# A change to a kernel

A Trainium2 kernel in raw Bass. Each change is traced through the code before it is run; then its result is given, and at the end why.

## The inputs

From the reference program:

~~~python
kernel_name = 'mk_sandwich_d1_jaxref_r8_a56e11'
_drawn_inputs = setup_inputs
def setup_inputs(seed: int=0):
    np.random.seed(seed)
    _w = jnp.asarray
    def _L0_attn_setup():
        import jax, jax.numpy as jnp
        import numpy as np
        DIM = 128
        BATCH = 4
        SEQ = 512
        key = jax.random.key(seed)
        ks = jax.random.split(key, 5)
        s = 1.0 / np.sqrt(DIM)
        x = jax.random.normal(ks[0], (BATCH, SEQ, DIM), dtype=jnp.float32)
        W_in = jax.random.uniform(ks[1], (DIM, DIM), jnp.float32, -s, s)
        b_in = jax.random.uniform(ks[2], (DIM,), jnp.float32, -s, s)
        W_out = jax.random.uniform(ks[3], (DIM, DIM), jnp.float32, -s, s)
        b_out = jax.random.uniform(ks[4], (DIM,), jnp.float32, -s, s)
        decay = jnp.float32(0.25)
        mix = jnp.float32(0.5)
        return {'x': x, 'W_in': W_in, 'b_in': b_in, 'W_out': W_out, 'b_out': b_out, 'decay': decay, 'mix': mix}
    _L0_attn_in = _L0_attn_setup()
    def _L0_ffn_setup():
        import jax, jax.numpy as jnp
        import numpy as np
        E = 8
        TOPK = 2
        D = 128
        F = 512
        B, S = (2, 64)
        def _gmm(x, W, expert_onehot):
            return jnp.einsum('te,td,edf->tf', expert_onehot, x, W)
        key = jax.random.key(seed)
        k1, k2, k3, k4, k5 = jax.random.split(key, 5)
        scale_d = 1.0 / np.sqrt(D)
        scale_f = 1.0 / np.sqrt(F)
        return {'inputs': jax.random.normal(k1, (B, S, D), jnp.float32), 'gate_kernel': jax.random.normal(k2, (D, E), jnp.float32) * scale_d, 'w0': jax.random.normal(k3, (E, D, F), jnp.float32) * scale_d, 'w1': jax.random.normal(k4, (E, D, F), jnp.float32) * scale_d, 'wo': jax.random.normal(k5, (E, F, D), jnp.float32) * scale_f}
    _L0_ffn_in = _L0_ffn_setup()
    _d = {'L0_attn_x': _L0_attn_in['x'], 'L0_attn_W_in': _L0_attn_in['W_in'], 'L0_attn_b_in': _L0_attn_in['b_in'], 'L0_attn_W_out': _L0_attn_in['W_out'], 'L0_attn_b_out': _L0_attn_in['b_out'], 'L0_attn_decay': _L0_attn_in['decay'], 'L0_attn_mix': _L0_attn_in['mix'], 'L0_ffn_gate_kernel': _L0_ffn_in['gate_kernel'], 'L0_ffn_w0': _L0_ffn_in['w0'], 'L0_ffn_w1': _L0_ffn_in['w1'], 'L0_ffn_wo': _L0_ffn_in['wo']}
    _x0 = _d['L0_attn_x']
    _d['L0_attn_x'] = jax.random.normal(jax.random.fold_in(jax.random.key(seed), 1), (8, 512, 128), dtype=_x0.dtype)
    del _x0
    return _d
def setup_inputs(seed=0):
    import zlib
    import numpy as np
    out = dict(_drawn_inputs(seed))
    spreads = {}
    factors = {}
    for name, (base, spread) in spreads.items():
        noise = np.random.default_rng([zlib.crc32(name.encode()), seed]).standard_normal(out[name].shape)
        drawn = base * np.exp(spread * noise) if base else spread * noise
        out[name] = jnp.asarray(drawn.astype(out[name].dtype))
    for name, factor in factors.items():
        out[name] = (out[name] * factor).astype(out[name].dtype)
    return out
~~~

## The kernel

This version passes the check below. Parts that the changes do not touch are left out, as marked.

~~~python
from contextlib import ExitStack
import concourse.bass as bass
from concourse import mybir
F32 = mybir.dt.float32
F32R = mybir.dt.float32r
BF16 = mybir.dt.bfloat16
I32 = mybir.dt.int32
U32 = mybir.dt.uint32
ALU = mybir.AluOpType
ACT = mybir.ActivationFunctionType
AX = mybir.AxisListType
P = 128
B, S, D = 8, 512, 128
E, F, K = 8, 512, 2
T = B * S
G = S // P
FC = F // P
EPS = 1e-5
REGION = T + P
ROW = D + 2
UNROLL = 8
TILES = -(-(T * K // P + E - 1) // UNROLL) * UNROLL
SPARE = TILES - T * K // P
NO_PAIR = 2 * K * T
WCOLS = E * F
W_CHUNKS = WCOLS // D
BIAS_ROWS = 96
Y_SLOTS = 4
def sandwich_kernel(nc, x_in, w_in_in, b_in_in, w_out_in, b_out_in, decay_in, mix_in,
                    gate_in, w0_in, w1_in, wo_in, out):
    ctx = ExitStack()
    with ctx:
        def sb(name, shape, dt=F32):
            return ctx.enter_context(nc.sbuf_tensor("sb_" + name, shape, dt))
        def sem(name):
            return ctx.enter_context(nc.semaphore(name))
        def pair(name, shape, dt=F32):
            return [sb(f"{name}{n}", shape, dt) for n in range(2)]
        expert_rows = nc.dram_tensor("expert_rows", [E * REGION + SPARE * P, ROW], F32)
        pair_rows = nc.dram_tensor("pair_rows", [T * K, D], F32)
# ... lines 41 to 46 left out
        w_inT = sb("w_inT", [P, D])
        w_outT = sb("w_outT", [P, D])
# ... lines 49 to 54 left out
        b_parts = sb("b_parts", [BIAS_ROWS, D], BF16)
# ... lines 56 to 58 left out
        decay_row = sb("decay_row", [P, S])
        ident = sb("ident", [P, P])
        ones_f = sb("ones_f", [P, P])
        ones_b = sb("ones_b", [P, P], BF16)
        before_b = sb("before_b", [P, P], BF16)
        eps = sb("eps", [P, 1])
        expert_i = sb("expert_i", [P, E], I32)
        expert_f = sb("expert_f", [P, E])
        region_f = sb("region_f", [P, E])
        token2_i = sb("token2_i", [P, B * G], I32)
        token2_f = sb("token2_f", [P, B * G])
        tile_i = sb("tile_i", [P, TILES], I32)
        tile_f = sb("tile_f", [P, TILES])
# ... lines 72 to 78 left out
        mixed, hidden, xn1_flat, shifted = (early[:, n * S:(n + 1) * S] for n in range(4))
        xn1 = xn1_flat.rearrange("p (j d) -> p j d", j=G)
        states = sb("states", [P, S])
        normed2 = sb("normed2", [P, G, D])
        row = pair("row", [P, G, ROW])
        xn2T = sb("xn2T", [P, S])
# ... lines 85 to 92 left out
        logit_gap = sb("logit_gap", [P, B * G])
        weight = sb("weight", [P, K, B * G])
        denom = sb("denom", [P, B * G])
        weight0_square = sb("weight0_square", [P, B * G])
# ... lines 97 to 115 left out
        silu = [w_raw[:, n * F:(n + 1) * F] for n in (0, 1)]
# ... lines 117 to 120 left out
        moe, normed4 = ([w_raw[:, 2 * WCOLS + n * G * D:2 * WCOLS + (n + 1) * G * D].rearrange(
            "p (j d) -> p j d", j=G) for n in ns] for ns in ((4, 5), (6, 7)))
        scaled_var = pair("scaled_var", [P, G])
        inv4 = pair("inv4_", [P, G])
        stats4, mv4 = pair("stats4_", [P, G, 6]), pair("mv4_", [P, G, 2])
        sd4, rs4, nm4 = pair("sd4_", [P, G]), pair("rs4_", [P, G]), pair("nm4_", [P, G])
        bank = [ctx.enter_context(nc.psum_tensor(f"bank{n}", [P, 512], F32)) for n in range(8)]
        p_xn1T, p_hidden, p_attn, p_xn2T, p_gate, p_rank = bank[:6]
# ... lines 129 to 131 left out
        s_small, s_bias_in = sem("small_in"), sem("bias_in")
        s_w_in = [sem("w0_in"), sem("w1_in"), sem("wo_in")]
        s_w_hi, s_w01_lo, s_wo_lo = sem("w_hi"), sem("w0_w1_lo"), sem("wo_lo")
        s_pool_const, s_pool_step, s_const = sem("pool_const"), sem("pool_step"), sem("const")
        s_wT_ps, s_wT = sem("wT_ps"), sem("wT")
# ... lines 137 to 143 left out
        s_exp = sem("exp")
# ... lines 145 to 152 left out
        def wait(eng, s, value):
            if not (isinstance(value, int) and value <= 0):
                eng.wait_ge(s, value)
        def wait_apart(eng, s, value):
            eng.wait_ge(s, value).then_inc(s_apart, 1)
        def in_range(n, count):
            return not isinstance(n, int) or 0 <= n < count
        def rounds_of_a(eng, a_round):
            for i in (-1, 0, 1):
                a_round(i, i % 2)
            with eng.Fori(2, B - 3, 2) as i:
                for r in (0, 1):
                    a_round(i + r, r)
            for i in range(B - 2, B + 2):
                a_round(i, i % 2)
        def rounds_of_d(eng, a_round):
            for i in (0, 1, 2):
                a_round(i, i % 2)
            with eng.Fori(3, B - 2, 2) as i:
                for r in (0, 1):
                    a_round(i + r, 1 - r)
            for i in (B - 1, B):
                a_round(i, i % 2)
        def rounds_of_tiles(eng, a_round):
            for k in range(UNROLL):
                a_round(0, k)
            with eng.Fori(UNROLL, TILES - UNROLL + 1, UNROLL) as base:
                for r in range(UNROLL):
                    a_round(base, r)
            for k in range(3):
                a_round(TILES, k)
        def x_tile(b):
            return lambda j: x[:, bass.ds(b * G + j, 1), :].rearrange("p o d -> p (o d)")
        def tiles_of(t, b):
            return t[:, bass.ds(b * G, G)]
        def pad_experts(eng, first_expert):
            eng.wait_ge(s_b, 2)
            for e in range(first_expert, E, 2):
                first = eng.value_load(pad_start_i[0:1, e:e + 1], min_val=e * REGION,
                                       max_val=e * REGION + T)
                eng.dma_start(expert_rows[bass.ds(first, P), :], pad_row[:]).then_inc(s_pads, 16)
        block = ctx.enter_context(nc.Block())
        @block.sync
        def _(sp):
            tokens = x_in.rearrange("b (j p) d -> p (b j) d", p=P)
            sp.dma_start(x[:, 0:G], tokens[:, 0:G]).then_inc(s_x0, 16)
            sp.dma_start(gate[:], gate_in).then_inc(s_small, 16)
            sp.dma_start(b_rows[:], b_out_in.rearrange("(o n) -> o n", o=1).broadcast_to(
                [BIAS_ROWS, D])).then_inc(s_bias_in, 16)
            sp.dma_start(x[:, G:2 * G], tokens[:, G:2 * G]).then_inc(s_x1, 16)
            sp.dma_start(x[:, 2 * G:], tokens[:, 2 * G:]).then_inc(s_x2, 16)
            sp.wait_ge(s_small, 16 * 6)
            for n, w in enumerate((w0_in, w1_in)):
                sp.dma_start(w_raw[:, n * WCOLS:(n + 1) * WCOLS].rearrange(
                    "p (e f) -> p e f", e=E), w.rearrange("e d f -> d e f")
                             ).then_inc(s_w_in[n], 16)
            sp.dma_start(w_raw[:, 2 * WCOLS:].rearrange("p (e c n) -> p e c n", e=E, c=FC),
                         wo_in.rearrange("e (c p) n -> p e c n", p=P)).then_inc(s_w_in[2], 16)
            pad_experts(sp, 0)
            sp.wait_ge(s_table, 1)
            def first_row(t):
                return sp.value_load(tile_row_i[0:1, bass.ds(t, 1)], min_val=0,
                                     max_val=E * REGION + (SPARE - 1) * P)
            def load_tile(first, r):
                sp.dma_start(taken_rows[r][:],
                             expert_rows[bass.ds(first, P), :]).then_inc(s_rows_in[r], 16)
            ahead = [first_row(r) for r in range(4)]
            sp.wait_ge(s_pads, 16 * E)
            sp.wait_ge(s_sent[0], 16 * K * G * (B // 2))
            sp.wait_ge(s_sent[1], 16 * K * G * (B // 2) + 16 * SPARE)
            for r in range(UNROLL):
                load_tile(ahead[r] if r < len(ahead) else first_row(r), r)
            with sp.Fori(UNROLL, TILES - UNROLL + 1, UNROLL) as base:
                for r in range(UNROLL):
                    sp.wait_ge(c["y"], base + (r - UNROLL + 1))
                    load_tile(first_row(base + r), r)
            for n in range(Y_SLOTS):
                sp.wait_ge(s_y_sent[n], 16 * (TILES // Y_SLOTS))
            pairs = pair_rows[:].rearrange("(b j p k) d -> b p j k d", b=B, p=P, k=K)
            def load_pairs(b, par):
# ... lines 233 to 267 left out
            def a_round(i, par):
                b = i - 2
                if in_range(b, B):
                    wait_apart(pool, a["place"], b + 1)
                    for j in range(G):
                        for k in range(K):
                            pool.indirect_dma_start(
                                expert_rows[:, :],
                                bass.IndirectOffsetOnAxis(ap=place[par][:, k, j:j + 1], axis=0),
                                row[par][:, j, :], None).then_inc(s_sent[par], 16)
            rounds_of_a(pool, a_round)
            def c_round(base, r):
                t = base + (r - 3)
                if in_range(t, TILES):
                    slot = (r - 3) % Y_SLOTS
                    wait_apart(pool, c["y"], t + 1)
                    pool.indirect_dma_start(
                        pair_rows[:, :], bass.IndirectOffsetOnAxis(ap=y_pair[slot][:, 0:1], axis=0),
                        y_rows[slot][:], None, bounds_check=T * K - 1,
                        oob_is_err=False).then_inc(s_y_sent[slot], 16)
# ... lines 288 to 307 left out
        def _(act):
            for to, of in ((decay, decay_in), (mix, mix_in)):
                act.dma_start(to[:], of.rearrange("(o n) -> o n", o=1).broadcast_to(
                    [P, 1])).then_inc(s_small, 16)
            act.dma_start(w_in[:], w_in_in).then_inc(s_small, 16)
            act.dma_start(w_out[:], w_out_in).then_inc(s_small, 16)
            act.dma_start(b_in[:], b_in_in.rearrange("(p o) -> p o", o=1)).then_inc(s_small, 16)
            act.wait_ge(s_const, 1)
            def root(sd, mv, b, name_in, name_out):
                act.wait_ge(a[name_in], b + 1)
                act.activation(sd[:], mv[:, :, 1], ACT.Sqrt, bias=eps[:]).then_inc(a[name_out], 1)
            def normalise(to, of, rs, nm, s_done):
                for j in range(G):
                    last = act.activation(to(j), of(j), ACT.Identity, scale=rs[:, j:j + 1],
                                          bias=nm[:, j:j + 1])
                last.then_inc(s_done, 1)
            def a_round(i, par):
                now, one, two, nxt = i, i - 1, i - 2, i + 1
                p1 = 1 - par
                if in_range(two, B):
                    act.wait_ge(a["xn2T_ps"], two + 1)
                    act.activation(xn2T[:], p_xn2T[:], ACT.Copy).then_inc(a["xn2T"], 1)
                if in_range(one, B):
                    root(sd2[p1], mv2[p1], one, "mv2", "sd2")
                    act.wait_ge(a["nm2"], one + 1)
                    normalise(lambda j: normed2[:, j, :],
                              lambda j: p_attn[:, j * D:(j + 1) * D], rs2[p1], nm2[p1],
                              a["normed2"])
                if in_range(now, B):
                    act.wait_ge(a["hidden_ps"], now + 1)
                    act.activation(hidden, p_hidden[:], ACT.Relu,
                                   bias=b_in[:]).then_inc(a["hidden"], 1)
                if in_range(nxt, B):
                    root(sd1[p1], mv1[p1], nxt, "mv1", "sd1")
                    act.wait_ge(a["nm1"], nxt + 1)
                    normalise(lambda j: xn1[:, j, :], x_tile(nxt), rs1[p1], nm1[p1],
                              a["xn1"])
                if in_range(one, B):
                    root(sd3[p1], mv3[p1], one, "mv3", "sd3")
                if in_range(nxt, B):
                    if isinstance(nxt, int) and nxt == 0:
                        act.wait_ge(s_const, 2)
                    act.wait_ge(a["xn1T_ps"], nxt + 1)
                    act.activation(shifted[:, 1:S], p_xn1T[:, 0:S - 1], ACT.Copy,
                                   scale=one_minus_mix[:]).then_inc(a["shifted"], 1)
                if in_range(one, B):
                    if p1:
                        wait(act, s_sent[1], 8 * K * G * (one - 1) + 16 * SPARE)
                    else:
                        wait(act, s_sent[0], 8 * K * G * one)
                    act.wait_ge(a["nm3"], one + 1)
                    normalise(lambda j: row[p1][:, j, 0:D], x_tile(one), rs3[p1], nm3[p1],
                              a["xn2"])
                if isinstance(now, int) and now in (0, 1):
                    round_weights(now)
            def round_weights(n):
                part = slice(n * W_CHUNKS, (n + 1) * W_CHUNKS)
                act.wait_ge(s_w_in[n], 16)
                act.activation(w_parts[:, part, 0, :], w_raw_chunks[:, part],
                               ACT.Copy).then_inc(s_w_hi, 1)
            rounds_of_a(act, a_round)
            pad_experts(act, 1)
            round_weights(2)
            act.wait_ge(a["gap"], B)
            act.activation(weight[:, 1, :], logit_gap[:], ACT.Exp).then_inc(s_exp, 1)
            def c_round(base, r):
                t = base + r
                if in_range(t, TILES):
                    act.wait_ge(c["xeT_ps"], t + 1)
                    act.activation(x_hi[r % 2][:], p_xeT[:, 0:P], ACT.Copy).then_inc(c["x_hi"], 1)
                t = base + (r - 1)
                if in_range(t, TILES):
                    act.wait_ge(c["l1_ps"], t + 1)
                    act.activation(silu[(r - 1) % 2][:], p_l1[:],
                                   ACT.Silu).then_inc(c["silu"], 1)
                t = base + (r - 2)
                if in_range(t, TILES):
                    act.wait_ge(c["gatedT_ps"], t + 1)
                    act.activation(g_hi[r % 2][:], p_gatedT[:], ACT.Copy).then_inc(c["g_hi"], 1)
            rounds_of_tiles(act, c_round)
            def d_round(i, par):
                if in_range(i, B):
                    act.wait_ge(d["scaled"], i + 1)
                    act.activation(sd4[par][:], scaled_var[par][:], ACT.Sqrt,
                                   bias=eps[:]).then_inc(d["sd"], 1)
                b = i - 1
                if in_range(b, B):
                    wait(act, d["out"], b - 1)
                    act.wait_ge(d["nm"], b + 1)
                    normalise(lambda j: normed4[1 - par][:, j, :],
                              lambda j: moe[1 - par][:, j, :], rs4[1 - par], nm4[1 - par],
                              d["normed"])
            rounds_of_d(act, d_round)
        @block.vector
        def _(dve):
            dve.memset(eps[:], EPS)
            dve.memset(shifted[:, 0:1], 0.0)
            dve.memset(b_parts[:], 0.0)
            dve.memset(taken[0][:, G, :], 0.0).then_inc(s_const, 1)
            def constants():
                dve.wait_ge(s_pool_const, 1)
# ... lines 409 to 411 left out
                dve.tensor_copy(tile_f[:], tile_i[:])
                dve.wait_ge(s_small, 16 * 6)
                dve.tensor_scalar(one_minus_mix[:], mix[:], -1.0, 1.0, ALU.mult,
                                  ALU.add).then_inc(s_const, 1)
                dve.tensor_scalar(decay_row[:].rearrange("p (j n) -> p j n", j=G),
                                  ones_f[:, None, :].broadcast_to([P, G, P]), decay[:], None,
                                  ALU.mult)
                dve.wait_ge(s_wT_ps, 1)
                dve.tensor_copy(w_inT[:], p_hidden[:, 0:D])
                dve.tensor_copy(w_outT[:], p_hidden[:, D:2 * D]).then_inc(s_wT, 1)
                dve.wait_ge(s_bias_in, 16)
                dve.tensor_copy(b_part[0][:], b_rows[:]).then_inc(s_const, 1)
                dve.wait_ge(s_const, 3)
                dve.tensor_tensor(b_rest[:], b_rows[:], b_part[0][:],
                                  ALU.subtract).then_inc(s_const, 1)
                dve.wait_ge(s_const, 4)
                dve.tensor_copy(b_part[1][:], b_rest[:]).then_inc(s_const, 1)
                dve.wait_ge(s_const, 5)
                dve.tensor_tensor(b_rest2[:], b_rest[:], b_part[1][:],
                                  ALU.subtract).then_inc(s_const, 1)
                dve.wait_ge(s_const, 6)
                dve.tensor_copy(b_part[2][:], b_rest2[:]).then_inc(s_const, 1)
                dve.wait_ge(s_const, 7)
                for n in range(3):
                    last = dve.tensor_copy(b_parts[32 * n:32 * n + 1, :],
                                           b_part[n][32 * n:32 * n + 1, :])
                last.then_inc(s_const, 1)
            def stats(to, rows, s_stats):
                for j in range(G):
                    last = dve.bn_stats(to[:, j, :], rows(j))
                last.then_inc(s_stats, 1)
            def mean_var(mv, of, b, s_stats, s_mv):
                wait_apart(dve, s_stats, b + 1)
                for j in range(G):
                    last = dve.bn_aggr(mv[:, j, :], of[:, j, :])
                last.then_inc(s_mv, 1)
            def minus_mean_over_sd(nm, mv, rs, b, s_rs, s_nm):
                dve.wait_ge(s_rs, b + 1)
                dve.scalar_tensor_tensor(out=nm[:], in0=mv[:, :, 0], scalar=-1.0, in1=rs[:],
                                         op0=ALU.mult, op1=ALU.mult).then_inc(s_nm, 1)
            def a_round(i, par):
                now, one, two, nxt = i, i - 1, i - 2, i + 1
                p1 = 1 - par
                if in_range(one, B):
                    wait_apart(dve, a["attn_ps"], one + 1)
                    stats(stats2[p1], lambda j: p_attn[:, j * D:(j + 1) * D], a["stats2"])
                    mean_var(mv2[p1], stats2[p1], one, a["stats2"], a["mv2"])
                if in_range(now, B):
                    dve.wait_ge(a["shifted"], now + 1)
                    dve.scalar_tensor_tensor(out=mixed, in0=p_xn1T[:], scalar=mix[:],
                                             in1=shifted, op0=ALU.mult,
                                             op1=ALU.add).then_inc(a["mixed"], 1)
                if in_range(one, B):
                    dve.wait_ge(a["sd2"], one + 1)
                    dve.reciprocal(rs2[p1][:], sd2[p1][:]).then_inc(a["rs2"], 1)
                    minus_mean_over_sd(nm2[p1], mv2[p1], rs2[p1], one, a["rs2"], a["nm2"])
                if in_range(nxt, B):
                    if isinstance(nxt, int) and nxt <= 2:
                        dve.wait_ge((s_x0, s_x1, s_x2)[nxt], 16)
                    stats(stats1[p1], x_tile(nxt), a["stats1"])
                    mean_var(mv1[p1], stats1[p1], nxt, a["stats1"], a["mv1"])
                if in_range(two, B):
                    top_two(two, par)
                if in_range(one, B):
                    dve.wait_ge(a["normed2"], one + 1)
                    dve.tensor_tensor(tiles_of(x, one), tiles_of(x, one), normed2[:],
                                      ALU.add).then_inc(a["x1"], 1)
                if in_range(nxt, B):
                    dve.wait_ge(a["sd1"], nxt + 1)
                    dve.reciprocal(rs1[p1][:], sd1[p1][:]).then_inc(a["rs1"], 1)
                    minus_mean_over_sd(nm1[p1], mv1[p1], rs1[p1], nxt, a["rs1"], a["nm1"])
                    if isinstance(nxt, int) and nxt == 0:
                        constants()
                if in_range(one, B):
                    wait_apart(dve, a["x1"], one + 1)
                    stats(stats3[p1], x_tile(one), a["stats3"])
                    mean_var(mv3[p1], stats3[p1], one, a["stats3"], a["mv3"])
                if in_range(now, B):
                    dve.wait_ge(a["hidden"], now + 1)
                    dve.tensor_tensor_scan(states[:], decay_row[:], hidden, 0.0,
                                           ALU.mult, ALU.add).then_inc(a["states"], 1)
                if in_range(two, B):
                    choose(two, par)
                if in_range(one, B):
                    dve.wait_ge(a["sd3"], one + 1)
                    dve.reciprocal(rs3[p1][:], sd3[p1][:]).then_inc(a["rs3"], 1)
                    minus_mean_over_sd(nm3[p1], mv3[p1], rs3[p1], one, a["rs3"], a["nm3"])
                if in_range(two, B):
                    find_places(two, par)
            def top_two(b, par):
                wait_apart(dve, a["gate_ps"], b + 1)
                logits = p_gate[:, 0:G * E].rearrange("p (j e) -> p j e", j=G)
                for j in range(G):
                    last = dve.max(top8[par][:, j, :], logits[:, j, :])
                last.then_inc(a["top8"], 1)
                wait_apart(dve, a["top8"], b + 1)
                for j in range(G):
                    last = dve.max_index(choice8[par][:, j, :], top8[par][:, j, :],
                                         logits[:, j, :])
                last.then_inc(a["choice"], 1)
                dve.tensor_tensor(logit_gap[:, bass.ds(b * G, G)], top8[par][:, :, 1],
                                  top8[par][:, :, 0], ALU.subtract).then_inc(a["gap"], 1)
            def choose(b, par):
                dve.wait_ge(a["choice"], b + 1)
                dve.tensor_copy(choice_f[par][:],
                                choice8[par][:, :, 0:K].rearrange("p j k -> p k j")
                                ).then_inc(a["row_done"], 1)
                dve.wait_ge(a["row_done"], b + 1)
                dve.tensor_tensor(
                    onehot[par][:].rearrange("p k j e -> p (k j) e"),
                    expert_f[:, None, :].broadcast_to([P, K * G, E]),
                    choice_f[par][:].rearrange("p k j -> p (k j)")[:, :, None].broadcast_to(
                        [P, K * G, E]), ALU.is_equal).then_inc(a["onehot"], 1)
                dve.tensor_copy(row[par][:, :, D + 1], choice_f[par][:, 0, :])
                dve.tensor_copy(row[par][:, :, D], token2_f[:, bass.ds(b * G, G)])
                dve.wait_ge(a["onehot"], b + 1)
                dve.tensor_tensor(taken[par][:, 0:G, :], onehot[par][:, 0], onehot[par][:, 1],
                                  ALU.add).then_inc(a["taken"], 1)
                dve.wait_ge(a["taken"], b + 1)
                with nc.allow_low_precision("whole numbers up to 32"):
                    dve.tensor_reduce(taken[1 - par][:, G, :],
                                      taken[par][:].rearrange("p j e -> p e j"), axis=AX.X,
                                      op=ALU.add).then_inc(a["total"], 1)
            def find_places(b, par):
                dve.wait_ge(a["rank_ps"], b + 1)
                dve.tensor_tensor(rank_f[par][:],
                                  p_rank[:, 0:G * E].rearrange("p (j e) -> p j e", j=G),
                                  region_f[:, None, :].broadcast_to([P, G, E]),
                                  ALU.add).then_inc(a["rank"], 1)
                dve.wait_ge(a["rank"], b + 1)
                for k in range(K):
                    last = dve.tensor_tensor(place4[par][:, k], onehot[par][:, k], rank_f[par][:],
                                             ALU.mult)
                last.then_inc(a["place4"], 1)
                dve.wait_ge(a["place4"], b + 1)
                with nc.allow_low_precision("whole numbers below 2 ** 24"):
                    dve.tensor_reduce(place[par][:], place4[par][:], axis=AX.X,
                                      op=ALU.add).then_inc(a["place"], 1)
            rounds_of_a(dve, a_round)
            steps = [0]
            def step(ins):
                steps[0] += 1
                ins.then_inc(s_b, 1)
                dve.wait_ge(s_b, steps[0])
# ... lines 556 to 572 left out
            dve.scalar_tensor_tensor(out=tile_row_i[:], in0=tile_f[:], scalar=float(P),
                                     in1=tile_row[:], op0=ALU.mult,
                                     op1=ALU.add).then_inc(s_table, 1)
            dve.wait_ge(s_w_hi, 3)
            dve.tensor_tensor(w_parts[:, 2 * W_CHUNKS:, 1, :], w_raw_chunks[:, 2 * W_CHUNKS:],
                              w_parts[:, 2 * W_CHUNKS:, 0, :].bitcast(F32),
                              ALU.subtract).then_inc(s_wo_lo, 1)
            dve.wait_ge(s_exp, 1)
            step(dve.tensor_scalar(denom[:], weight[:, 1, :], 1.0, None, ALU.add))
            step(dve.reciprocal(weight[:, 0, :], denom[:]))
            step(dve.tensor_tensor(weight0_square[:], weight[:, 0, :], weight[:, 0, :], ALU.mult))
            def c_round(base, r):
                t = base + r
                if in_range(t, TILES):
                    dve.wait_ge(c["x_hi"], t + 1)
                    dve.tensor_tensor(x_lo[r % 2][:], p_xeT[:, 0:P], x_hi[r % 2][:].bitcast(F32),
                                      ALU.subtract).then_inc(c["x_lo"], 1)
                t = base + (r - 1)
                if in_range(t, TILES):
                    dve.wait_ge(c["silu"], t + 1)
                    dve.wait_ge(c["l2_ps"], t + 1)
                    dve.tensor_tensor(gated[(r - 1) % 2][:], p_l2[:], silu[(r - 1) % 2][:],
                                      ALU.mult).then_inc(c["gated"], 1)
                t = base + (r - 2)
                if in_range(t, TILES):
                    dve.wait_ge(c["g_hi"], t + 1)
                    dve.tensor_tensor(g_lo[r % 2][:], p_gatedT[:], g_hi[r % 2][:].bitcast(F32),
                                      ALU.subtract).then_inc(c["g_lo"], 1)
                t = base + (r - 3)
                if in_range(t, TILES):
                    slot = (r - 3) % Y_SLOTS
                    dve.wait_ge(c["y_ps"], t + 1)
                    wait(dve, s_y_sent[slot],
                         (16 // Y_SLOTS) * base + 16 * ((r - 3) // Y_SLOTS))
                    source = taken_rows[(r - 3) % UNROLL]
                    dve.scalar_tensor_tensor(
                        out=y_pair[slot][:], in0=source[:, D + 1:D + 2],
                        scalar=tile_expert[:, bass.ds(t, 1)], in1=source[:, D:D + 1],
                        op0=ALU.not_equal, op1=ALU.add)
                    half = p_y[(r - 3) % 2]
                    dve.tensor_reduce(y_rows[slot][:],
                                      half[:, 0:2 * D].rearrange("p (h d) -> p d h", h=2),
                                      axis=AX.X, op=ALU.add).then_inc(c["y"], 1)
            rounds_of_tiles(dve, c_round)
            def d_round(i, par):
                one, p1 = i - 1, 1 - par
                if in_range(i, B):
                    dve.wait_ge(s_pairs_in[par], 8 * (i - par) + 16)
                    wait(dve, d["normed"], i - 1)
                    for j in range(G):
                        last = dve.scalar_tensor_tensor(
                            out=moe[par][:, j, :], in0=pairs_in[par][:, j, 1, :],
                            scalar=weight[:, 1, bass.ds(i * G + j, 1)],
                            in1=pairs_in[par][:, j, 0, :], op0=ALU.mult, op1=ALU.add)
                    last.then_inc(d["moe"], 1)
                if in_range(one, B):
                    dve.wait_ge(d["sd"], one + 1)
                    dve.reciprocal(inv4[p1][:], sd4[p1][:]).then_inc(d["inv"], 1)
                if in_range(i, B):
                    wait_apart(dve, d["moe"], i + 1)
                    stats(stats4[par], lambda j: moe[par][:, j, :], d["stats"])
                if in_range(one, B):
                    dve.wait_ge(d["inv"], one + 1)
                    dve.tensor_tensor(rs4[p1][:], inv4[p1][:],
                                      weight[:, 0, bass.ds(one * G, G)],
                                      ALU.mult).then_inc(d["rs"], 1)
                if in_range(i, B):
                    mean_var(mv4[par], stats4[par], i, d["stats"], d["mv"])
                if in_range(one, B):
                    minus_mean_over_sd(nm4[p1], mv4[p1], rs4[p1], one, d["rs"], d["nm"])
                if in_range(i, B):
                    dve.wait_ge(d["mv"], i + 1)
                    dve.tensor_tensor(scaled_var[par][:], mv4[par][:, :, 1],
                                      weight0_square[:, bass.ds(i * G, G)],
                                      ALU.mult).then_inc(d["scaled"], 1)
            rounds_of_d(dve, d_round)
        @block.tensor
        def _(pe):
            pe.wait_ge(s_pool_const, 1)
            pe.wait_ge(s_small, 16 * 6)
            pe.transpose(p_hidden[:, 0:D], w_in[:], ident[:])
            pe.transpose(p_hidden[:, D:2 * D], w_out[:], ident[:]).then_inc(s_wT_ps, 1)
            def a_round(i, par):
                now, two, nxt = i, i - 2, i + 1
                if in_range(two, B):
                    pe.wait_ge(a["xn2"], two + 1)
                    for j in range(G):
                        last = pe.transpose(p_xn2T[:, j * P:(j + 1) * P], row[par][:, j, 0:D],
                                            ident[:])
                    last.then_inc(a["xn2T_ps"], 1)
                    pe.wait_ge(a["xn2T"], two + 1)
                    for j in range(G):
                        last = pe.matmul(p_gate[:, j * E:(j + 1) * E],
                                         xn2T[:, j * P:(j + 1) * P], gate[:], start=True,
                                         stop=True)
                    last.then_inc(a["gate_ps"], 1)
                if in_range(now, B):
                    if isinstance(now, int) and now == 0:
                        pe.wait_ge(s_wT, 1)
                    pe.wait_ge(a["mixed"], now + 1)
                    pe.matmul(p_hidden[:], w_inT[:], mixed, start=True,
                              stop=True).then_inc(a["hidden_ps"], 1)
                if in_range(two, B):
                    pe.wait_ge(a["total"], two + 1)
                    pe.matmul(p_rank[:, 0:G * E], before_b[:],
                              taken[par][:, 0:G, :].rearrange("p j e -> p (j e)"), start=True,
                              stop=False)
                    for j in range(G - 1):
                        pe.matmul(p_rank[:, (j + 1) * E:G * E], ones_b[:],
                                  taken[par][:, j:j + 1, :].broadcast_to([P, G - 1 - j, E]),
                                  start=False, stop=False)
                    pe.matmul(p_rank[:, 0:G * E], ones_b[:],
                              taken[par][:, G:G + 1, :].broadcast_to([P, G, E]), start=False,
                              stop=True).then_inc(a["rank_ps"], 1)
                if in_range(now, B):
                    if isinstance(now, int) and now == 0:
                        pe.wait_ge(s_const, 8)
                    pe.wait_ge(a["states"], now + 1)
                    pe.matmul(p_attn[:], ones_b[0:BIAS_ROWS, :],
                              b_parts[:, None, :].broadcast_to([BIAS_ROWS, G, D]), start=True,
                              stop=False)
                    for j in range(G):
                        last = pe.matmul(p_attn[:, j * D:(j + 1) * D],
                                         states[:, j * P:(j + 1) * P], w_outT[:],
                                         start=False, stop=(j == G - 1))
                    last.then_inc(a["attn_ps"], 1)
                if in_range(nxt, B):
                    pe.wait_ge(a["xn1"], nxt + 1)
                    for j in range(G):
                        last = pe.transpose(p_xn1T[:, j * P:(j + 1) * P], xn1[:, j, :],
                                            ident[:])
                    last.then_inc(a["xn1T_ps"], 1)
            rounds_of_a(pe, a_round)
            pe.wait_ge(a["place"], B)
            pe.matmul(p_rank[:, 0:E], ones_b[:], taken[B % 2][:, G, :], start=True,
                      stop=True).then_inc(s_count_ps, 1)
            pe.wait_ge(s_table, 1)
            def chunk_of(t):
                return pe.value_load(tile_chunk_i[0:1, bass.ds(t, 1)], min_val=0,
                                     max_val=(E - 1) * FC)
            def layer(to, x_hi, x_lo, first_chunk):
                w_hi, w_lo = (w_parts[:, bass.ds(first_chunk, FC), part, :] for part in (0, 1))
                pe.matmul(to, x_hi, w_hi, start=True, stop=False)
                pe.matmul(to, x_lo, w_hi, start=False, stop=False)
                return pe.matmul(to, x_hi, w_lo, start=False, stop=True)
            chunks = {}
            def c_round(base, r):
                t = base + r
                if in_range(t, TILES + 1):
                    wait(pe, c["x_lo"], t)
                if in_range(t, TILES):
                    pe.wait_ge(s_rows_in[r % UNROLL],
                               (16 // UNROLL) * base + 16 * (r // UNROLL + 1))
                    pe.transpose(p_xeT[:, 0:P], taken_rows[r % UNROLL][:, 0:D],
                                 ident[:]).then_inc(c["xeT_ps"], 1)
                t = base + (r - 1)
                if in_range(t, TILES):
                    if isinstance(t, int) and t == 0:
                        pe.wait_ge(s_w01_lo, 2)
                    chunks[r] = chunk_of(t)
                    n = (r - 1) % 2
                    wait(pe, c["silu"], t)
                    layer(p_l1[:], x_hi[n][:], x_lo[n][:], chunks[r]).then_inc(c["l1_ps"], 1)
                    wait(pe, c["gated"], t)
                    layer(p_l2[:], x_hi[n][:], x_lo[n][:],
                          chunks[r] + W_CHUNKS).then_inc(c["l2_ps"], 1)
                t = base + (r - 2)
                if in_range(t, TILES + 1):
                    wait(pe, c["g_lo"], t)
                if in_range(t, TILES):
                    if isinstance(t, int) and t == TILES - 1:
                        pe.wait_ge(c["gated"], TILES)
                    for n in range(FC):
                        last = pe.transpose(p_gatedT[:, n * P:(n + 1) * P],
                                            gated[r % 2][:, n * P:(n + 1) * P], ident[:])
                    last.then_inc(c["gatedT_ps"], 1)
                t = base + (r - 3)
                if in_range(t, TILES):
                    if isinstance(t, int) and t == 0:
                        pe.wait_ge(s_wo_lo, 1)
                    chunk = chunks[r - 2] if r >= 2 else chunk_of(t)
                    to = p_y[(r - 3) % 2]
                    for n in range(FC):
                        wo = w_parts[:, bass.ds(chunk + (2 * W_CHUNKS + n), 1), :, :]
                        of = slice(n * P, (n + 1) * P)
                        pe.matmul(to[:, 0:2 * D], g_hi[(r - 3) % 2][:, of],
                                  wo.rearrange("p o t d -> p (o t d)"), start=(n == 0),
                                  stop=False)
                        last = pe.matmul(to[:, 0:D], g_lo[(r - 3) % 2][:, of],
                                         wo[:, :, 0, :].rearrange("p o d -> p (o d)"),
                                         start=False, stop=(n == FC - 1))
                    last.then_inc(c["y_ps"], 1)
            rounds_of_tiles(pe, c_round)
_INS = ["L0_attn_x", "L0_attn_W_in", "L0_attn_b_in", "L0_attn_W_out", "L0_attn_b_out",
        "L0_attn_decay", "L0_attn_mix", "L0_ffn_gate_kernel", "L0_ffn_w0", "L0_ffn_w1",
        "L0_ffn_wo"]
def kernel(**inputs):
# ... lines 770 to 775 left out
    for name in _INS:
        array = np.ascontiguousarray(inputs[name]).reshape(np.shape(inputs[name]) or (1,))
        arrays["in_" + name] = array
        args.append(nc.dram_tensor("in_" + name, array.shape, _mybir.dt.from_np(array.dtype),
                                   kind="ExternalInput").ap())
    out = nc.dram_tensor("out_dram", (B, S, D), F32, kind="ExternalOutput").ap()
# ... lines 782 to 785 left out
~~~

## The check

Each version is built for the chip and then run in the instruction-level simulator with its race detector on. The run must end, and the outputs must be finite and agree with the reference within bounds. A version can fail by a data race, a semaphore race, a deadlock, NaN or inf, wrong values, a read of memory that it has not written, or a refusal by the build. The simulator fills memory that was never written with NaN and refuses most reads of bytes that still belong to an earlier tile.

## Change 1, to the kernel above

~~~diff
--- before.py
+++ after.py
@@ -200,8 +200,8 @@
             sp.dma_start(b_rows[:], b_out_in.rearrange("(o n) -> o n", o=1).broadcast_to(
                 [BIAS_ROWS, D])).then_inc(s_bias_in, 16)
             sp.dma_start(x[:, G:2 * G], tokens[:, G:2 * G]).then_inc(s_x1, 16)
+            sp.wait_ge(s_small, 16 * 6)
             sp.dma_start(x[:, 2 * G:], tokens[:, 2 * G:]).then_inc(s_x2, 16)
-            sp.wait_ge(s_small, 16 * 6)
             for n, w in enumerate((w0_in, w1_in)):
                 sp.dma_start(w_raw[:, n * WCOLS:(n + 1) * WCOLS].rearrange(
                     "p (e f) -> p e f", e=E), w.rearrange("e d f -> d e f")
@@ -324,9 +324,6 @@
             def a_round(i, par):
                 now, one, two, nxt = i, i - 1, i - 2, i + 1
                 p1 = 1 - par
-                if in_range(two, B):
-                    act.wait_ge(a["xn2T_ps"], two + 1)
-                    act.activation(xn2T[:], p_xn2T[:], ACT.Copy).then_inc(a["xn2T"], 1)
                 if in_range(one, B):
                     root(sd2[p1], mv2[p1], one, "mv2", "sd2")
                     act.wait_ge(a["nm2"], one + 1)
@@ -339,6 +336,10 @@
                                    bias=b_in[:]).then_inc(a["hidden"], 1)
                 if in_range(nxt, B):
                     root(sd1[p1], mv1[p1], nxt, "mv1", "sd1")
+                if in_range(two, B):
+                    act.wait_ge(a["xn2T_ps"], two + 1)
+                    act.activation(xn2T[:], p_xn2T[:], ACT.Copy).then_inc(a["xn2T"], 1)
+                if in_range(nxt, B):
                     act.wait_ge(a["nm1"], nxt + 1)
                     normalise(lambda j: xn1[:, j, :], x_tile(nxt), rs1[p1], nm1[p1],
                               a["xn1"])
@@ -366,10 +367,9 @@
                 act.activation(w_parts[:, part, 0, :], w_raw_chunks[:, part],
                                ACT.Copy).then_inc(s_w_hi, 1)
             rounds_of_a(act, a_round)
+            round_weights(2)
             pad_experts(act, 1)
-            round_weights(2)
-            act.wait_ge(a["gap"], B)
-            act.activation(weight[:, 1, :], logit_gap[:], ACT.Exp).then_inc(s_exp, 1)
+            act.activation(silu[0][:, 0:1], eps[:], ACT.Silu)
             def c_round(base, r):
                 t = base + r
                 if in_range(t, TILES):
@@ -385,11 +385,9 @@
                     act.wait_ge(c["gatedT_ps"], t + 1)
                     act.activation(g_hi[r % 2][:], p_gatedT[:], ACT.Copy).then_inc(c["g_hi"], 1)
             rounds_of_tiles(act, c_round)
+            act.wait_ge(a["gap"], B)
+            act.activation(weight[:, 1, :], logit_gap[:], ACT.Exp).then_inc(s_exp, 1)
             def d_round(i, par):
-                if in_range(i, B):
-                    act.wait_ge(d["scaled"], i + 1)
-                    act.activation(sd4[par][:], scaled_var[par][:], ACT.Sqrt,
-                                   bias=eps[:]).then_inc(d["sd"], 1)
                 b = i - 1
                 if in_range(b, B):
                     wait(act, d["out"], b - 1)
@@ -397,6 +395,10 @@
                     normalise(lambda j: normed4[1 - par][:, j, :],
                               lambda j: moe[1 - par][:, j, :], rs4[1 - par], nm4[1 - par],
                               d["normed"])
+                if in_range(i, B):
+                    act.wait_ge(d["scaled"], i + 1)
+                    act.activation(sd4[par][:], scaled_var[par][:], ACT.Sqrt,
+                                   bias=eps[:]).then_inc(d["sd"], 1)
             rounds_of_d(act, d_round)
         @block.vector
         def _(dve):
@@ -419,6 +421,7 @@
                 dve.wait_ge(s_wT_ps, 1)
                 dve.tensor_copy(w_inT[:], p_hidden[:, 0:D])
                 dve.tensor_copy(w_outT[:], p_hidden[:, D:2 * D]).then_inc(s_wT, 1)
+            def split_bias():
                 dve.wait_ge(s_bias_in, 16)
                 dve.tensor_copy(b_part[0][:], b_rows[:]).then_inc(s_const, 1)
                 dve.wait_ge(s_const, 3)
@@ -470,8 +473,6 @@
                         dve.wait_ge((s_x0, s_x1, s_x2)[nxt], 16)
                     stats(stats1[p1], x_tile(nxt), a["stats1"])
                     mean_var(mv1[p1], stats1[p1], nxt, a["stats1"], a["mv1"])
-                if in_range(two, B):
-                    top_two(two, par)
                 if in_range(one, B):
                     dve.wait_ge(a["normed2"], one + 1)
                     dve.tensor_tensor(tiles_of(x, one), tiles_of(x, one), normed2[:],
@@ -487,16 +488,19 @@
                     stats(stats3[p1], x_tile(one), a["stats3"])
                     mean_var(mv3[p1], stats3[p1], one, a["stats3"], a["mv3"])
                 if in_range(now, B):
+                    if isinstance(now, int) and now == 0:
+                        split_bias()
                     dve.wait_ge(a["hidden"], now + 1)
                     dve.tensor_tensor_scan(states[:], decay_row[:], hidden, 0.0,
                                            ALU.mult, ALU.add).then_inc(a["states"], 1)
                 if in_range(two, B):
-                    choose(two, par)
+                    top_two(two, par)
                 if in_range(one, B):
                     dve.wait_ge(a["sd3"], one + 1)
                     dve.reciprocal(rs3[p1][:], sd3[p1][:]).then_inc(a["rs3"], 1)
                     minus_mean_over_sd(nm3[p1], mv3[p1], rs3[p1], one, a["rs3"], a["nm3"])
                 if in_range(two, B):
+                    choose(two, par)
                     find_places(two, par)
             def top_two(b, par):
                 wait_apart(dve, a["gate_ps"], b + 1)
@@ -577,10 +581,6 @@
             dve.tensor_tensor(w_parts[:, 2 * W_CHUNKS:, 1, :], w_raw_chunks[:, 2 * W_CHUNKS:],
                               w_parts[:, 2 * W_CHUNKS:, 0, :].bitcast(F32),
                               ALU.subtract).then_inc(s_wo_lo, 1)
-            dve.wait_ge(s_exp, 1)
-            step(dve.tensor_scalar(denom[:], weight[:, 1, :], 1.0, None, ALU.add))
-            step(dve.reciprocal(weight[:, 0, :], denom[:]))
-            step(dve.tensor_tensor(weight0_square[:], weight[:, 0, :], weight[:, 0, :], ALU.mult))
             def c_round(base, r):
                 t = base + r
                 if in_range(t, TILES):
@@ -614,6 +614,10 @@
                                       half[:, 0:2 * D].rearrange("p (h d) -> p d h", h=2),
                                       axis=AX.X, op=ALU.add).then_inc(c["y"], 1)
             rounds_of_tiles(dve, c_round)
+            dve.wait_ge(s_exp, 1)
+            step(dve.tensor_scalar(denom[:], weight[:, 1, :], 1.0, None, ALU.add))
+            step(dve.reciprocal(weight[:, 0, :], denom[:]))
+            step(dve.tensor_tensor(weight0_square[:], weight[:, 0, :], weight[:, 0, :], ALU.mult))
             def d_round(i, par):
                 one, p1 = i - 1, 1 - par
                 if in_range(i, B):
@@ -628,18 +632,15 @@
                 if in_range(one, B):
                     dve.wait_ge(d["sd"], one + 1)
                     dve.reciprocal(inv4[p1][:], sd4[p1][:]).then_inc(d["inv"], 1)
-                if in_range(i, B):
-                    wait_apart(dve, d["moe"], i + 1)
-                    stats(stats4[par], lambda j: moe[par][:, j, :], d["stats"])
-                if in_range(one, B):
                     dve.wait_ge(d["inv"], one + 1)
                     dve.tensor_tensor(rs4[p1][:], inv4[p1][:],
                                       weight[:, 0, bass.ds(one * G, G)],
                                       ALU.mult).then_inc(d["rs"], 1)
+                    minus_mean_over_sd(nm4[p1], mv4[p1], rs4[p1], one, d["rs"], d["nm"])
                 if in_range(i, B):
+                    wait_apart(dve, d["moe"], i + 1)
+                    stats(stats4[par], lambda j: moe[par][:, j, :], d["stats"])
                     mean_var(mv4[par], stats4[par], i, d["stats"], d["mv"])
-                if in_range(one, B):
-                    minus_mean_over_sd(nm4[p1], mv4[p1], rs4[p1], one, d["rs"], d["nm"])
                 if in_range(i, B):
                     dve.wait_ge(d["mv"], i + 1)
                     dve.tensor_tensor(scaled_var[par][:], mv4[par][:, :, 1],
@@ -654,6 +655,12 @@
             pe.transpose(p_hidden[:, D:2 * D], w_out[:], ident[:]).then_inc(s_wT_ps, 1)
             def a_round(i, par):
                 now, two, nxt = i, i - 2, i + 1
+                if in_range(now, B):
+                    if isinstance(now, int) and now == 0:
+                        pe.wait_ge(s_wT, 1)
+                    pe.wait_ge(a["mixed"], now + 1)
+                    pe.matmul(p_hidden[:], w_inT[:], mixed, start=True,
+                              stop=True).then_inc(a["hidden_ps"], 1)
                 if in_range(two, B):
                     pe.wait_ge(a["xn2"], two + 1)
                     for j in range(G):
@@ -666,12 +673,24 @@
                                          xn2T[:, j * P:(j + 1) * P], gate[:], start=True,
                                          stop=True)
                     last.then_inc(a["gate_ps"], 1)
+                if in_range(nxt, B):
+                    pe.wait_ge(a["xn1"], nxt + 1)
+                    for j in range(G):
+                        last = pe.transpose(p_xn1T[:, j * P:(j + 1) * P], xn1[:, j, :],
+                                            ident[:])
+                    last.then_inc(a["xn1T_ps"], 1)
                 if in_range(now, B):
                     if isinstance(now, int) and now == 0:
-                        pe.wait_ge(s_wT, 1)
-                    pe.wait_ge(a["mixed"], now + 1)
-                    pe.matmul(p_hidden[:], w_inT[:], mixed, start=True,
-                              stop=True).then_inc(a["hidden_ps"], 1)
+                        pe.wait_ge(s_const, 8)
+                    pe.wait_ge(a["states"], now + 1)
+                    pe.matmul(p_attn[:], ones_b[0:BIAS_ROWS, :],
+                              b_parts[:, None, :].broadcast_to([BIAS_ROWS, G, D]), start=True,
+                              stop=False)
+                    for j in range(G):
+                        last = pe.matmul(p_attn[:, j * D:(j + 1) * D],
+                                         states[:, j * P:(j + 1) * P], w_outT[:],
+                                         start=False, stop=(j == G - 1))
+                    last.then_inc(a["attn_ps"], 1)
                 if in_range(two, B):
                     pe.wait_ge(a["total"], two + 1)
                     pe.matmul(p_rank[:, 0:G * E], before_b[:],
@@ -684,24 +703,6 @@
                     pe.matmul(p_rank[:, 0:G * E], ones_b[:],
                               taken[par][:, G:G + 1, :].broadcast_to([P, G, E]), start=False,
                               stop=True).then_inc(a["rank_ps"], 1)
-                if in_range(now, B):
-                    if isinstance(now, int) and now == 0:
-                        pe.wait_ge(s_const, 8)
-                    pe.wait_ge(a["states"], now + 1)
-                    pe.matmul(p_attn[:], ones_b[0:BIAS_ROWS, :],
-                              b_parts[:, None, :].broadcast_to([BIAS_ROWS, G, D]), start=True,
-                              stop=False)
-                    for j in range(G):
-                        last = pe.matmul(p_attn[:, j * D:(j + 1) * D],
-                                         states[:, j * P:(j + 1) * P], w_outT[:],
-                                         start=False, stop=(j == G - 1))
-                    last.then_inc(a["attn_ps"], 1)
-                if in_range(nxt, B):
-                    pe.wait_ge(a["xn1"], nxt + 1)
-                    for j in range(G):
-                        last = pe.transpose(p_xn1T[:, j * P:(j + 1) * P], xn1[:, j, :],
-                                            ident[:])
-                    last.then_inc(a["xn1T_ps"], 1)
             rounds_of_a(pe, a_round)
             pe.wait_ge(a["place"], B)
             pe.matmul(p_rank[:, 0:E], ones_b[:], taken[B % 2][:, G, :], start=True,
@@ -729,13 +730,18 @@
                 if in_range(t, TILES):
                     if isinstance(t, int) and t == 0:
                         pe.wait_ge(s_w01_lo, 2)
-                    chunks[r] = chunk_of(t)
+                    if r == 0:
+                        chunks[0] = chunk_of(t)
                     n = (r - 1) % 2
                     wait(pe, c["silu"], t)
                     layer(p_l1[:], x_hi[n][:], x_lo[n][:], chunks[r]).then_inc(c["l1_ps"], 1)
                     wait(pe, c["gated"], t)
                     layer(p_l2[:], x_hi[n][:], x_lo[n][:],
                           chunks[r] + W_CHUNKS).then_inc(c["l2_ps"], 1)
+                if r + 1 < UNROLL and in_range(base + r, TILES):
+                    chunks[r + 1] = chunk_of(base + r)
+                if in_range(base + (r - 3), TILES):
+                    chunk = chunks[r - 2] if r >= 2 else chunk_of(base + (r - 3))
                 t = base + (r - 2)
                 if in_range(t, TILES + 1):
                     wait(pe, c["g_lo"], t)
@@ -750,7 +756,6 @@
                 if in_range(t, TILES):
                     if isinstance(t, int) and t == 0:
                         pe.wait_ge(s_wo_lo, 1)
-                    chunk = chunks[r - 2] if r >= 2 else chunk_of(t)
                     to = p_y[(r - 3) % 2]
                     for n in range(FC):
                         wo = w_parts[:, bass.ds(chunk + (2 * W_CHUNKS + n), 1), :, :]
~~~

### Trace

**1. Hunks in order.**
- SP: the wait `s_small >= 96` moves ahead of the load of `x[:, 2*G:]`.
- ACT `a_round`: the `xn2T` copy (`p_xn2T`) moves between `root(sd1)` and the `nm1` wait.
- ACT tail: `round_weights(2)` goes before `pad_experts`; a new Silu writes `silu[0][:, 0:1]`; Exp goes after the tile rounds; in `d_round`, normalise comes before Sqrt.
- DVE: `split_bias` is cut out of `constants`; `top_two` and `choose` move later; the `denom` steps follow the tile rounds; `d_round` is regrouped.
- PE `a_round`: new order is hidden, xn2T/gate, xn1T, attn, rank. In `c_round`, chunk loads run one round earlier.

**2. SP.** `s_small` counts gate on SP and decay, mix, w_in, w_out, b_in on ACT: 6 × 16 = 96. ACT issues its five before any wait. Data for batches 2 and up is guarded by `dve.wait_ge((s_x0, s_x1, s_x2)[nxt], 16)` at nxt=2. No cycle.

**3. Phase A, is there a cycle?** Middle round i=4 (now 4, one 3, two 2, nxt 5).
- DVE: attn_ps(3), mixed(4), nm2(3), mv1(5), x1(3), nm1(5), mv3(3), states(4), top_two(2), nm3(3), choose and places(2).
- ACT: normed2(3), hidden(4), sd1(5), xn2T(2), xn1(5), sd3(3), shifted(5), xn2(3).
- PE: hidden_ps(4), xn2T_ps(2), gate_ps(2), xn1T_ps(5), attn_ps(4), rank_ps(2).

PE's gate needs ACT's xn2T(2), which needs nm2(3), hidden_ps(4) and mv1(5); all lie earlier on their queues. ACT's nm1(5) needs normed2(3) on DVE, already issued. PE's xn1T_ps(5) needs xn1(5), which follows xn2T(2), and that needs only PE's earlier transpose. `top_two` needs gate_ps(2), and nothing before that needs nm3(3). rank needs total(2), after nm3(3), which needs sd3(3). No cycle closes. Round -1 has only nxt work; rounds 8 and 9 only drop items.

**4. PSUM banks in phase A.**
- `p_xn1T`: xn1T(5) is now written before states(4). Its last reader is mixed(4), and PE has already passed `pe.wait_ge(a["mixed"], now + 1)`.
- `p_hidden`: hidden_ps(4) waits for mixed(4), queued on DVE behind the wait for hidden(3), so ACT's read is over. In round 0, `s_wT` guards the weight transposes.
- `p_attn`: states(4) follows the DVE wait for normed2(3), so both readers have finished.
- `p_gate`: can gate(2) overwrite logits that `top_two(1)` still reads? mixed(4) follows `choose(1)`, which waited on `choice`. In rounds 8 and 9 there is no mixed; xn2(6) and xn2(7) follow nm3, which DVE issues after that `max_index`, and nm3's own `rs3` wait sits in between. DVE is strict FIFO. Ordered.
- `p_rank`: total(2) comes after find_places(1).

**5. SBUF in phase A.** hidden(4) overwrites the scan input of states(3); ACT waited on mv2(3), hence attn_ps(3), hence states(3). xn1(5) overwrites the source of xn1T_ps(4), which ACT waited on before shifted(4). `choose` writes columns D and D+1 of `row[par]`; the DMA from the same slot two batches back was waited on by ACT before xn2, and gate_ps follows xn2. Columns 0:D, which PE reads, are disjoint. `taken[1-par][:, G]` was last read by the rank matmul of the previous round, whose `rank_ps` DVE waited on.

**6. `split_bias`.** `s_const` is 1 after the memsets and 2 after `one_minus_mix`; ACT needs 2 in round -1. Round 0 raises it 3..8 before DVE waits on hidden(0). PE needs 8 before attn(0) and waits for states(0) as well. The scan reads `decay_row`, written in `constants`; the waits on 3 to 7 still stand between. The bias scratch declarations are partly left out.

**7. `round_weights(2)` earlier.** It no longer follows `s_b >= 2`. Does the write into `w_parts` hit `early`, whose home is left out? After its rounds ACT has waited on nm2(7), which implies attn_ps(7), states(7), hidden_ps(7) and mixed(7), and on xn1T_ps(7). Every printed reader of mixed, hidden, xn1 and shifted is behind it under any aliasing. `s_w_in[2]` is filled by SP before its pads.

**8. The warm-up Silu.** `silu[0]` is `w_raw[:, 0:F]`, so column 0 of raw w0 is overwritten. Raw w0 was loaded under `s_w_in[0]`, and its hi rounding ran on ACT itself. The remaining reader makes the low part and raises `s_w01_lo`; its lines are left out. Previously the first silu write followed l1_ps, hence `s_w01_lo >= 2`; the new write has no such wait. Could the read be pending? If it is on Pool, the printed run from `a_round` through `rounds_of_a` into `c_round` leaves no room after phase A, so it precedes Pool's first indirect DMA. ACT waits on `s_sent` from batch 2 on and so follows that DMA. If it is on DVE in the omitted steps, only `s_b >= 2` orders it. The printed lines show no violation, but this remains the weakest place. `eps` is ready by `s_const >= 1`, and the real silu write waits for `l1_ps`, which follows `x_lo` and so ACT's own `x_hi`, issued after the warm-up.

**9. Exp and weights.** `logit_gap` and `weight` are own buffers; nothing in the tile rounds reads `weight`, `denom` or `weight0_square`. ACT issues Exp after its tile rounds and DVE waits on it after its own. The `step` numbering continues; other `s_b` waits need only 2.

**10. Chunks.** Round r stores `chunks[r + 1]` for t=base+r, exactly what round r+1 uses (t=base+(r+1)-1). base=0: r=0 loads chunks[1] for tile 0; r=1 uses it, and r=3 uses `chunks[1]` for tile 0. Loop: r=0 loads chunks[0] for base-1 itself; r=7 loads none. Second layer: r=0,1 load directly, r=7 uses chunks[5] for base+4. base=TILES: r=0 loads chunks[0] for TILES-1, and r=2 uses it. The condition defining `chunk` equals that of its use. One more live register at most; no printed limit is reached.

**11. Phase D.** DVE round i: moe(i), inv/rs/nm(i-1), stats/mv/scaled(i). ACT round i: normalise(i-1), sd(i). sd(i-1) comes from ACT's previous round and needs scaled(i-1) from DVE's previous round: no cycle. `rs4[p1]` is rewritten after DVE's wait `normed >= i-1`, so batch i-3 of that slot is finished. `sd4[par]` is written after scaled(i), behind inv(i-2). The waits on `inv`, `rs`, `moe`, `stats` and `mv` remain.

**12. Weighing.** No cycle and no unguarded printed access was found. The riskiest new access is the Silu write into `w_raw` column 0; ACT's `s_sent` waits close it if Pool makes the low parts before its rounds. The forecast is a pass; a data race there would be the likeliest failure.

Verdict before the run: it passes the check (chance of passing: 80 in 100).

### Result

The version failed with a data race.

~~~text
RaceCondition: Single-core race (core 0)
WRITE(sb_w_raw) without proper synchronization with prior op READ(sb_w_raw) which is Pool instruction #25, but this WRITE is only synchronized with Pool instructions through #16.
Prior Instruction I-476 :  PL TensorTensor wait:S[w_hi]>=1 out=[dt.float32r@sb_w_parts_set+128:[[24576, 128], [256, 32], [1, 128]]] in=[dt.float32@sb_w_raw_set:[[12288, 128], [1, 4096]], dt.float32@sb_w_parts_set:[[24576, 128], [256, 32], [1, 128]]] op=AluOpType.subtract  update:S[w0_w1_lo]++1
[cut]
~~~

## Trying a fix

Step 8 named this pair but took it for ordered; the run refutes that. The message's read is Pool instruction #25, the w0 subtract `I-476`, which waits for `w_hi>=1`, reads 4096 columns of `sb_w_raw` from column 0 and raises `w0_w1_lo`. The write is the added `act.activation(silu[0][:, 0:1], eps[:], ACT.Silu)`, ordered only behind Pool's #16. ACT's `s_sent` waits count DMA completions, which evidently do not cover this subtract. Before the change, the first write to `silu[0]` followed `l1_ps`, hence PE's `s_w01_lo >= 2`. The warm-up needs that wait itself. The count is 2, as on PE, because a count of 1 relies on left-out lines for which half came first. No other printed write to the raw w0 columns comes ahead of `l1_ps`.

~~~diff
--- before.py
+++ after.py
@@ -370,4 +370,5 @@
             round_weights(2)
             pad_experts(act, 1)
+            act.wait_ge(s_w01_lo, 2)
             act.activation(silu[0][:, 0:1], eps[:], ACT.Silu)
             def c_round(base, r):
~~~

A count of 2 means that both low parts are complete, so the reader of column 0 has finished before the Silu writes. The risk is a cycle: ACT now stops before its tile rounds. By then it has raised `s_w_hi` to 3 and issued its pads, and PE needs the same count before `l1_ps` of tile 0, so the low parts most likely need nothing later from ACT. A second race hidden by the first, in left-out aliases of `early` or the bias scratch, weighs more. Chance of passing: 85 in 100.

The patched version passed the check.

The run confirms that ACT's wait for `s_w01_lo` closes the race; it was a run in the simulator, not on a chip. It cures the fault and keeps the warm-up. By the semaphore's name `w0_w1_lo`, the count of 2 also waits for w1's low part, whose bytes the Silu leaves alone; the line that raises it is left out, and no run tried 1. "No other printed write to the raw w0 columns" is false: SP's load is one, ordered before the subtract through `s_w_in[0]` and `s_w_hi`. The forecast's "most likely" guessed at left-out Pool lines.

## Why change 1 failed

The rule comes from the message and the code: a write over bytes that another engine reads must be ordered after that read, here by a wait tied to it. The tile rounds had inherited one through `l1_ps`; the warm-up had none.

No run here shows whether a chip could be harmed too. The overview page of the Trainium skill says that engines synchronise only through semaphores. If the write came first, column 0 of w0's low part would be computed from the wrong value.

The trace in hindsight. Step 8 found the right write, the bytes and the lost wait, then argued it away. It assumed that Pool makes the low parts before its first indirect DMA, because the printed run "leaves no room after phase A". That does not follow: lines are left out after Pool's `c_round` definition, and the call of its tile rounds is not printed either.

Even the assumed placement does not close the step. The GPSIMD page of the Trainium skill says that completion gates what waits on that instruction's own semaphore, and that consecutive Pool instructions are no barrier between the Q7 cores.

"The printed lines show no violation" was therefore wrong. In the version traced, the only printed wait on the read's semaphore is PE's, and ACT inherits it after the new write. Step 12 repeated the error as "no unguarded printed access was found" and again rested the pass on `s_sent`. Of the steps that bear on the result, 3 and 10 hold on recounting.

To carry over. When a warm-up or dummy instruction writes into a buffer that overlays live data, find each earlier reader of those bytes and check that the writing engine is ordered after it, for example by a wait, directly or through a chain, on the semaphore that the reader raises. A later DMA's completion on the same Pool queue does not stand in for it when the reader is a Pool compute instruction, unless Pool waited for the read, or drained, before it issued that DMA.
